# A change to a kernel

A Trainium2 kernel in raw Bass. Each change is traced through the code before it is run; then its result is given, and at the end why.

## The kernel

This version passes the check below. Parts that the changes do not touch are left out, as marked.

~~~python
from contextlib import ExitStack
import concourse.bass as bass
from concourse import mybir
F32 = mybir.dt.float32
F32R = mybir.dt.float32r
I32 = mybir.dt.int32
ALU = mybir.AluOpType
ACT = mybir.ActivationFunctionType
AX_X, AX_XY = mybir.AxisListType.X, mybir.AxisListType.XY
P = 128
MASKED = 1.0e30
EPS = 1.0e-5
ALPHA = 0.2
# ... lines 14 to 25 stand in the diff
    "gru_agg": ("light",), "gru_turn": ("light",), "gru_fin": ("light", "yf"),
    "prep_hh": ("prep",), "prep_ih": ("prep",), "prep_wl": ("prep",), "prep_w3": ("prep",), "prep_mul": ("prep",),
# ... lines 28 to 34 stand in the diff
    if name == "att_xt" and not blocked(*a):
        out.append("light")
    if name == "att_wh":
# ... lines 38 to 50 left out
    if name == "att_norm" and a[0] == "pre" and (a[1] % 2 == 1 or a[1] == 0):
        out.append("x1")
    return out
HALF = """
att_pv(post,-3,1)
# ... lines 56 to 68 stand in the diff
        rel_h1(-2,1)  att_exp(pre,1,0)  gru_turn(-1,1,1)
gru_r(0,0,1)  att_norm(post,-3,1)  rel_y1(-2,1)  att_spread(pre,1,1,0)  att_scores(post,-2,0,0)
# ... lines 71 to 85 stand in the diff
gru_in(-1,2,1)  att_pt(pre,1,1,0)  att_pt(pre,1,1,1)  post_load(-1,0)  gru_n(-1,2,1)  att_norm(pre,1,0)  att_rows(post,-2,1)
        att_spread(post,-2,1,0)
gru_agg(0,1,0)
gru_agg(0,1,1)  att_pv(pre,1,1)  att_exp(pre,1,1)  gru_new(-1,2,1)  att_res(pre,1,1)
gru_hn(0,1,0)
gru_rzh(0,1,0)  gru_fin(-1,0)  att_norm(pre,1,1)  rel_bias(-1,0)
# ... lines 92 to 223 left out
gru_in(-1,2,1)  gru_n(-1,2,1)  rel_y1(-2)  gru_new(-1,2,1)  att_prob(post,-3)  att_pt(post,-3,0)  rel_rest(-2)  gru_fin(-1,0)
        att_pv(post,-3)  gru_norm(-1,0)  post_load(-1)  rel_bias(-1)  rel_norm(-2)  rel_adjt(-1)  att_xt(post,-2)
        rel_mask(-1)  att_exp(post,-3)  att_res(post,-3)  att_wh(post,-2,0)  rel_h1(-1)  att_wh(post,-2,1)
        att_direct(post,-2,0)  att_store(post,-4)  rel_y1(-1)  rel_rest(-1)  att_prob(post,-2)  att_pt(post,-2,0)
        att_pv(post,-2)  att_norm(post,-3)  rel_norm(-1)  att_xt(post,-1)  att_exp(post,-2)  att_store(post,-3)
        att_res(post,-2)  att_wh(post,-1,0)  att_wh(post,-1,1)  att_direct(post,-1,0)  att_norm(post,-2)  att_prob(post,-1)
        att_pt(post,-1,0)  att_pv(post,-1)  att_exp(post,-1)  att_store(post,-2)  att_res(post,-1)  att_norm(post,-1)
        att_store(post,-1)
# ... lines 232 to 237 stand in the diff
    for word in text.split():
        name, args = word[:-1].split("(")
        steps.append((name,) + tuple(a if a in ("pre", "post") else int(a) for a in args.split(",") if a))
    return steps
def placed(step, t, halves):
    name, a = step[0], step[1:]
    kind, a = (a[:1], a[1:]) if name.startswith("att") else ((), a)
    k = t + a[0]
    if name.startswith("gru"):
# ... lines 247 to 253 stand in the diff
    def from_end(step):
        name, a = step[0], step[1:]
        at = 1 if name.startswith("att") else 0
        return (name,) + a[:at] + (a[at] + (halves if name.startswith("gru") else 2 * halves - 2),) + a[at + 1:]
    first, last = steps_of(FIRST), [from_end(s) for s in steps_of(LAST)]
# ... lines 259 to 273 left out
def bass_gnn_stack(nc, x, adj, L0_gnn_W, L0_gnn_a_src, L0_gnn_a_dst, L1_gnn_weight, L1_gnn_w_ih,
                   L1_gnn_w_hh, L1_gnn_b_ih, L1_gnn_b_hh, L2_gnn_adj, L2_gnn_weight, L2_gnn_bias,
                   L3_gnn_W, L3_gnn_a, out):
    B, N, D = x.shape
    R = L2_gnn_weight.shape[0]
    H0, F0 = L0_gnn_a_src.shape
    C = D // P
    G3 = 3 * D
    NL = L1_gnn_weight.shape[0]
    HALVES, UNITS = B // 4 + 1, B // 2
    assert N == P and C == 2 and B % 8 == 0 and HALVES >= 10 and R == 4 and NL == 3
    order = program_order(HALVES)
# ... lines 286 to 290 left out
    with ExitStack() as ctx:
        def sb(name, shape, dt=F32):
            return ctx.enter_context(nc.sbuf_tensor(name, shape, dt))
        def sem(name):
            return ctx.enter_context(nc.semaphore(name))
        psum = ctx.enter_context(nc.psum_tensor("psum", [P, 8, 512], F32))
        ident = sb("ident", [P, P])
# ... lines 298 to 313 left out
        with ExitStack() as early:
# ... lines 315 to 323 left out
            parts = [tmp(f"part{i}", [P, B // SCANS, N], I32) for i in range(SLOTS["scan"])]
        g_hn = [sb(f"g_hn{c}", [P, 512]) for c in range(2)]
        g_r, g_n = sb("g_r", [P, 512]), sb("g_n", [P, 512])
# ... lines 327 to 333 stand in the diff
        y_t[1] = sb("y_t1", [P, 2, D])
        x3 = [sb(f"x3{i}", [P, 2, D]) for i in range(SLOTS["x3"])]
        out_t, last_hn = sb("out_t", [P, 2, D]), sb("last_hn", [P, 2 * D])
        last_cells = [sb(f"last_{what}0", [P, 2, P]) for what in ("scores", "turned")]
        x1[0], ht[0], y_t[0] = sb("x10", [P, 4, D]), sb("ht0", [P, C, 4 * P]), sb("y_t0", [P, 2, D])
        adj_i = [sb(f"adj_i{i}", [P, 2, P], I32) for i in range(2)]
        xs = [sb(f"x_blocks{i}", [P, C, 2 * P]) for i in range(SLOTS["xs"])]
# ... lines 341 to 345 left out
        moments = [sb(f"moments{i}", [P, 2, 2]) for i in range(4)]
# ... lines 347 to 353 stand in the diff
        edges = [sb(f"edges{b}", [P, 4, P]) for b in range(2)]
        ht_h = [sb(f"ht_h{b}", [P, C, 4 * P], F32R) for b in range(2)]
        ht_l = [sb(f"ht_l{b}", [P, C, 4 * P], F32R) for b in range(2)]
        hn = sb("hn", [P, 4, D])
# ... lines 358 to 363 stand in the diff
                self.w_h, self.w_l = w_h, w_l
                cells = heads if heads > 1 else 2
                self.pen = [sb(f"{name}_pen{i}", [P, 2, P]) for i in range(SLOTS[kind + "_pen"])]
# ... lines 367 to 374 left out
                self.kept = [nc.dram_tensor(f"{name}_kept{i}", (2, heads, P), F32, kind="Internal").ap() for i in range(2)]
                self.xt_psum = sem("%s_xt_psum" % name)
                self.xt_high = sem("%s_xt_high" % name)
# ... lines 378 to 395 left out
                self.y_ready = sem("%s_y_ready" % name)
# ... lines 397 to 410 stand in the diff
        s_hr_ps, s_hr, s_yr_ps, s_yr = sem("hr_psum"), sem("hr_ready"), sem("rest_psum"), sem("rest_added")
        s_x3, s_outn, s_out = sem("x3_ready"), sem("out_ready"), sem("out_stored")
# ... lines 413 to 420 left out
        s_rested = sem("relations_added")
# ... lines 422 to 430 left out
        s_part = [sem(f"part_loaded{i}") for i in range(SLOTS["scan"])]
        s_scan, s_top, s_top_ps, s_others = sem("parts_scanned"), sem("tops_joined"), sem("top_turned"), sem("others_ready")
        block = ctx.enter_context(nc.Block())
        LIGHT, PREP = psum[:, 0:4, :], psum[:, 4:8, :]
        PIECES = [s for s in order if s[0] in ("prep_hh", "prep_ih", "prep_wl", "prep_w3", "prep_mul")]
        def prepped(eng, *step):
            eng.wait_ge(s_prep_lo, PIECES.index(step) + 1)
# ... lines 438 to 463 left out
        def ring(resource, *step):
            n = uses[(resource,) + step]
            return n % SLOTS[resource], n // SLOTS[resource]
# ... lines 467 to 472 stand in the diff
        def scores_slot(kind, u, q):
            return slot(kind + "_t", "att_spread" if u in ROWED[kind] else "att_direct", kind, u, q)
# ... lines 475 to 477 left out
        def after(eng, semaphore, value):
            if value > 0:
                eng.wait_ge(semaphore, value)
        def stand(eng):
            eng.sem_inc(s_stood, 1)
        def last_read(resource, name, *a):
            if name.startswith("att"):
                kind, u, q = a[0], a[1], a[2] if len(a) > 2 else 0
                L = LAY[kind]
                return {
                    ("light", "att_xt"): (L.xt_low, u + 1), ("light", "att_wh"): (L.wh_ready, 2 * u + q + 1),
                    ("rows", "att_rows"): (L.rows_kept, u in ROWED[kind] and 64 * (rowed(kind, u) + 1)),
                    ("light", "att_direct"): (L.shifted, scores_done(L, u, q)), (kind + "_t", "att_direct"): (L.pt_psum, L.qs * u + q + 1),
                    ("light", "att_pt"): (L.pt_ready, L.qs * u + q + 1), ("light", "att_pv"): (L.hn_ready, u + 1),
                    ("xt", "att_xt"): (L.wh_psum, 2 * u + 2), ("wh", "att_wh"): (L.pv_psum, u + 1),
                    (kind + "_t", "att_spread"): (L.pt_psum, L.qs * u + q + 1), (kind + "_pt", "att_pt"): (L.pv_psum, u + 1),
                    (kind + "_hn", "att_pv"): (L.y_ready, u + 1),
# ... lines 495 to 511 stand in the diff
                }[resource, name], a[0] + 1
            if name == "gru_load":
                return s_edges, a[0] + 1
            if name == "gru_turn0":
                return s_ht0_l, 2 * a[0] + a[1] + 1
            if name == "gru_agg":
# ... lines 518 to 528 left out
        def take(eng, resource, *step):
            n = uses[(resource,) + step]
            if n >= SLOTS[resource]:
                eng.wait_ge(*last_read(resource, *takers[resource][n - SLOTS[resource]]))
            return n % SLOTS[resource]
# ... lines 534 to 537 left out
        def t_slots(kind, u):
            return [(scores_slot(kind, u, q if kind == "pre" else 0), h if kind == "pre" else q, q, h)
                    for q in range(2) for h in range(LAY[kind].heads)]
        @block.sync
        def _(sp):
# ... lines 543 to 558 stand in the diff
            def load_first():
                sp.dma_start(w0_raw[:], L0_gnn_W.rearrange("(c p) o -> p c o", p=P)).then_inc(s_w0, 16)
            def load_hh():
                sp.dma_start(hh_raw[:], L1_gnn_w_hh.rearrange("(m p) d -> p m d", p=P)).then_inc(s_hh, 16)
            def load_ih():
                sp.dma_start(ih_raw[:], L1_gnn_w_ih.rearrange("(m p) d -> p m d", p=P)).then_inc(s_ih, 16)
            def load_wl():
                sp.dma_start(wl_raw[:], L1_gnn_weight.rearrange("l (c p) e -> p l c e", p=P)).then_inc(s_wl, 16)
            def load_rest():
                sp.dma_start(w3_raw[:], L3_gnn_W.rearrange("(o p) i -> p o i", p=P)).then_inc(s_rest, 16)
                sp.dma_start(wr1_raw[:], L2_gnn_weight[0].rearrange("(c p) o -> p c o", p=P)).then_inc(s_rest, 16)
                sp.dma_start(wrs[:], L2_gnn_weight[1:R].rearrange("r (c p) o -> p r c o", p=P)).then_inc(s_rest, 16)
            def scan(n):
                i = take(sp, "scan", "scan", n)
                size = B // SCANS
                sp.dma_start(parts[i][:], adj[n * size:(n + 1) * size].rearrange("g n m -> n g m")).then_inc(s_part[i], 16)
            def att_rows(kind, u):
                L, i = LAY[kind], slot("rows", "att_rows", kind, u)
                n = rowed(kind, u)
                sp.wait_ge(L.rows_ready, n + 1)
                for spread in L.spread:
                    after(sp, spread, 16 * (n - 1))
                for b in range(P // TURN):
                    rows = score_rows[i][(b + 1) * TURN - L.heads:(b + 1) * TURN]
                    sp.dma_start(L.kept[n % 2][:, :, b * TURN:(b + 1) * TURN].rearrange("q h n -> h q n"), rows).then_inc(L.rows_kept, 16)
            def att_spread(kind, u, q):
                L, i = LAY[kind], rowed(kind, u) % 2
                ti = take(sp, kind + "_t", "att_spread", kind, u, q)
                sp.wait_ge(L.rows_kept, 64 * (rowed(kind, u) + 1))
                n = L.heads if kind == "pre" else 2
# ... lines 589 to 595 stand in the diff
            mm, turn = nc.tensor.matmul, nc.tensor.transpose
            any_other = None
# ... lines 598 to 601 left out
            def flag():
                i = take(pe, "light", "flag")
                pe.wait_ge(s_top, 1)
                turn(LIGHT[0:1, i, 0:P], top[:], ident[:]).then_inc(s_top_ps, 1)
# ... lines 606 to 643 left out
            def att_xt(kind, u):
# ... lines 645 to 647 left out
                if kind == "pre":
                    if u == 0:
                        pe.wait_ge(s_id, 1)
                    xi, rounds = ring("x", "pre_load", u)
                    pe.wait_ge(s_x[xi], 16 * (rounds + 1))
                    src = x_in[xi]
                else:
                    pe.wait_ge(s_x3, u + 1)
# ... lines 656 to 659 left out
                last.then_inc(L.xt_psum, 1)
            def att_wh(kind, u, q):
# ... lines 662 to 669 left out
            def att_direct(kind, u, q):
# ... lines 671 to 678 left out
            def att_pt(kind, u, q):
                L, i = LAY[kind], take(pe, "light", "att_pt", kind, u, q)
                cells = [s for s in t_slots(kind, u) if kind == "post" or s[2] == q]
                pe.wait_ge(L.prob, 2 * L.heads * u + (L.heads * (q + 1) if kind == "pre" else 2))
                for k, (ti, at, _, _) in enumerate(cells):
                    last = turn(LIGHT[:, i, k * P:(k + 1) * P], L.scores[ti][:, at, :], ident[:])
                last.then_inc(L.pt_psum, 1)
            def att_pv(kind, u):
                L, i = LAY[kind], take(pe, "light", "att_pv", kind, u)
                w = slot("wh", "att_wh", kind, u, 0)
                pe.wait_ge(L.pt_ready, L.qs * (u + 1))
                for q in range(2):
                    for h in range(L.heads):
                        pi = slot(kind + "_pt", "att_pt", kind, u, q if kind == "pre" else 0)
                        at = (q * L.heads + h) * L.f
# ... lines 694 to 705 stand in the diff
                    for q in range(2):
                        last = mm(dst[:, (2 * c + q) * P:(2 * c + q + 1) * P], x2[b][:, at + q, c * P:(c + 1) * P], mask[:, q, :], start=True, stop=True)
                return last
            def rel_h1(u):
                i = take(pe, "light", "rel_h1", u)
                pe.wait_ge(s_x2, u + 1)
                pe.wait_ge(s_mt1, u + 1)
                neighbours(LIGHT[:, i, :], u, mt1).then_inc(s_h1_ps, 1)
            def rel_y1(u):
# ... lines 715 to 723 left out
            def rel_rest(u):
# ... lines 725 to 727 left out
                with pe.If(any_other > 0):
                    for r in range(2, R + 1):
                        n = (R - 1) * u + r - 1
                        pe.wait_ge(s_mtr, n)
                        if r > 2:
                            pe.wait_ge(s_yr, n + -1)
                        neighbours(LIGHT[:, i, :], u, mtr).then_inc(s_hr_ps, 1)
# ... lines 735 to 746 left out
            def gru_agg(k, l, c):
                i = take(pe, "light", "gru_agg", k, l, c)
                if l == 0:
                    pe.wait_ge(s_x1, units(k)[-1] + 1)
                    pe.wait_ge(s_edges, k + 1)
# ... lines 752 to 766 left out
            def gru_hn(k, l, c):
# ... lines 768 to 775 left out
            def gru_rzh(k, l, c):
                after(pe, s_r, half_of_turn(k, l, c) - 1)
                accumulate(R_PS[:, nodes_of(k)], gate_terms(rows_of(0, c), whh_h, whh_l, ht_h[k % 2], ht_l[k % 2], nodes_of(k)), True, False)
                after(pe, s_z, half_of_turn(k, l, c) - 1)
                accumulate(Z_PS[:, nodes_of(k)], gate_terms(rows_of(1, c), whh_h, whh_l, ht_h[k % 2], ht_l[k % 2], nodes_of(k)), True, False)
# ... lines 781 to 784 left out
            def gru_z(k, l, c):
                accumulate(Z_PS[:, nodes_of(k)], gate_terms(rows_of(1, c), wc_h[:, l], wc_l[:, l], ag_h, ag_l, nodes_of(k)), False, True).then_inc(s_pz, 1)
            def gru_in(k, l, c):
                after(pe, s_t2, half_of_turn(k, l, c) - 1)
                accumulate(IN_PS[:, nodes_of(k)], gate_terms(rows_of(2, c), wc_h[:, l], wc_l[:, l], ag_h, ag_l, nodes_of(k)), True, True).then_inc(s_pi, 1)
# ... lines 790 to 795 left out
            def gru_turn(k, l, hf):
                pe.wait_ge(s_hnew, half_of_turn(k, l, 1))
                turn_back(take(pe, "light", "gru_turn", k, l, hf), k, hf, s_nd_ps)
            def gru_fin(k, hf):
                pe.wait_ge(s_hnew, half_of_turn(k, NL - 1, 1))
# ... lines 801 to 807 stand in the diff
        def _(act):
            f = nc.scalar.activation
# ... lines 810 to 822 left out
            def prep_first():
                act.wait_ge(s_w0, 16)
                f(w0_h[:, :, 0:D], w0_raw[:], ACT.Copy).then_inc(s_first_hi, 1)
                act.wait_ge(s_first_pr, 4)
                f(w0_h[:, :, D:D + 2 * H0], aug0[:], ACT.Copy).then_inc(s_first_hi, 1)
            def prep_last():
                act.wait_ge(s_rest, 48)
                f(wr1_h[:], wr1_raw[:], ACT.Copy).then_inc(s_last_hi, 1)
                prepped(act, "prep_w3")
                f(w3_h[:, :, 0:D], w3T[:], ACT.Copy).then_inc(s_last_hi, 1)
                act.wait_ge(s_last_pr, 4)
                f(w3_h[:, :, D:D + 2], aug3[:], ACT.Copy).then_inc(s_last_hi, 1)
            def high(dst, src, *step, scale=1.0):
                act.wait_ge(s_prep_ps, PIECES.index(step) + 1)
                f(dst, src, ACT.Copy, scale=scale).then_inc(s_prep_hi, 1)
# ... lines 838 to 844 left out
            def prep_w3():
                high(w3T[:, 0, :], PREP[:, slot("prep", "prep_w3"), 0:D], "prep_w3")
            def prep_mul(l, j):
                i = slot("prep", "prep_mul", l, j)
                high(columns(wc_h[:, l], j), bank_columns(i, j), "prep_mul", l, j)
            def att_xt(kind, u):
# ... lines 851 to 860 stand in the diff
                L, i = LAY[kind], slot("light", "att_wh", kind, u, q)
                if q == 0:
                    take(act, "wh", "att_wh", kind, u, 0)
                w = slot("wh", "att_wh", kind, u, 0)
                act.wait_ge(L.wh_psum, 2 * u + q + 1)
                f(wh[w][:, q, 0:L.cols], LIGHT[:, i, 0:L.cols], ACT.Copy).then_inc(L.wh_ready, 1)
            def att_direct(kind, u, q):
# ... lines 868 to 870 left out
                act.wait_ge(L.sc_psum, DIRECT[kind].index((u, q)) + 1)
# ... lines 872 to 875 left out
            def att_scores(kind, u, q):
                L = LAY[kind]
                w = slot("wh", "att_wh", kind, u, 0)
                ti = slot(kind + "_t", "att_spread", kind, u, q)
                act.wait_ge(L.spread[q], 16 * (rowed(kind, u) + 1))
                cells = [(q, h) for h in range(L.heads)] if kind == "pre" else [(0, 0), (1, 0)]
                for k, (g, h) in enumerate(cells):
                    f(L.scores[ti][:, k, :], L.scores[ti][:, k, :], ACT.Identity, bias=wh[w][:, g, D + h:D + h + 1]).then_inc(L.shifted, 1)
            def att_prob(kind, u):
                L = LAY[kind]
                after(act, L.inv_ready, u)
                for ti, at, q, h in t_slots(kind, u):
                    if at == 0:
                        act.wait_ge(L.masked, L.qs * u + (q if L.qs == 2 else 0) + 1)
                    f(L.scores[ti][:, at, :], L.scores[ti][:, at, :], ACT.Exp, bias=L.low[ti][:, at:at + 1], scale=-1.0,
                      accum_out=L.sum[:, q, h:h + 1]).then_inc(L.prob, 1)
            def att_pt(kind, u, q):
                if kind == "pre" and q == 1:
                    return
                L, i = LAY[kind], slot("light", "att_pt", kind, u, q)
                pi = take(act, kind + "_pt", "att_pt", kind, u, q)
                act.wait_ge(L.pt_psum, L.qs * u + q + 1)
                n = L.heads if kind == "pre" else 2
                f(L.turned[pi][:, 0:n, :].rearrange("p h n -> p (h n)"), LIGHT[:, i, 0:n * P], ACT.Copy).then_inc(L.pt_ready, 1)
            def att_exp(kind, u):
                L = LAY[kind]
# ... lines 902 to 912 stand in the diff
                act.wait_ge(s_h1_ps, u + 1)
                f(h1_h[:].rearrange("p c n -> p (c n)"), LIGHT[:, i, :], ACT.Copy).then_inc(s_h1h, 1)
            def rel_rest(u):
                i = slot("light", "rel_rest", u)
                with act.If(any_other > 0):
                    for r in range(2, R + 1):
                        act.wait_ge(s_hr_ps, (R - 1) * u + r - 1)
                        f(hr_t[:].rearrange("p c n -> p (c n)"), LIGHT[:, i, :], ACT.Copy).then_inc(s_hr, 1)
            def gru_turn0(k, c):
                i = slot("light", "gru_turn0", k, c)
                act.wait_ge(s_turn_ps, 2 * k + c + 1)
                f(ht[k % 2][:, c, nodes_of(k)], LIGHT[:, i, nodes_of(k)], ACT.Copy).then_inc(s_ht0, 1)
            def gru_agg(k, l, c):
                i = slot("light", "gru_agg", k, l, c)
                if c == 0:
                    take(act, "agg", "gru_agg", k, l, c)
                act.wait_ge(s_ag_ps, half_of_turn(k, l, c))
                f(ag_h[:, c, nodes_of(k)], LIGHT[:, i, nodes_of(k)], ACT.Copy).then_inc(s_ag_h, 1)
            def gru_hn(k, l, c):
                if k == 0 and l == 0:
                    act.wait_ge(s_bias, 4)
                act.wait_ge(s_ph, half_of_turn(k, l, c))
                after(act, s_n, half_of_turn(k, l, c) - 2)
                f(g_hn[c][:, nodes_of(k)], HN_PS[:, nodes_of(k)], ACT.Identity, bias=bias_hn[:, c:c + 1]).then_inc(s_hnb, 1)
# ... lines 937 to 940 left out
            def gru_z(k, l, c):
                act.wait_ge(s_pz, half_of_turn(k, l, c))
                f(g_z[c][:, nodes_of(k)], Z_PS[:, nodes_of(k)], ACT.Tanh, bias=bias_rz[:, 2 + c:3 + c], scale=0.5).then_inc(s_z, 1)
            def gru_n(k, l, c):
                act.wait_ge(s_t2, half_of_turn(k, l, c))
                after(act, s_hnew, half_of_turn(k, l, c) - 1)
                f(g_n[:, nodes_of(k)], g_hn[c][:, nodes_of(k)], ACT.Tanh, bias=bias_in[:, c:c + 1]).then_inc(s_n, 1)
            def gru_turn(k, l, hf):
                i = slot("light", "gru_turn", k, l, hf)
                if hf == 0 or k == 0:
                    take(act, "nodes", "gru_turn", k, l, hf)
                act.wait_ge(s_nd_ps, turned_back(k, l, hf))
                f(hn[:, 2 * hf:2 * hf + 2, :].rearrange("p q d -> p (q d)"), LIGHT[:, i, :], ACT.Copy).then_inc(s_nd, 1)
# ... lines 954 to 958 left out
            def rel_norm(u):
                take(act, "x3", "rel_norm", u)
                scale_rows(2, u, x3[slot("x3", "rel_norm", u)], s_x3)
            def gru_norm(k, hf):
                u = 2 * k - 1 + hf
                after(act, s_rested, u - 3)
                scale_rows(3, u, x2[k % 2][:, 2 * hf:2 * hf + 2, :], s_x2)
            def att_store(kind, u):
                act.wait_ge(s_outn, u + 1)
# ... lines 968 to 974 stand in the diff
        def _(dve):
            tt, stt, ts = nc.vector.tensor_tensor, nc.vector.scalar_tensor_tensor, nc.vector.tensor_scalar
# ... lines 977 to 981 left out
            def scan(n):
                i, rounds = ring("scan", "scan", n)
                dve.wait_ge(s_part[i], 16 * (rounds + 1))
                nc.vector.tensor_reduce(tops[:, n:n + 1], parts[i][:], AX_XY, ALU.max).then_inc(s_scan, 1)
            def flag():
# ... lines 987 to 989 left out
                nc.vector.tensor_reduce(topT[:], LIGHT[0:1, slot("light", "flag"), 0:P], AX_X, ALU.max).then_inc(s_top, 1)
                dve.wait_ge(s_top, 2)
                ts(others[:], topT[:], 2.0, None, ALU.is_ge).then_inc(s_others, 1)
# ... lines 993 to 1019 left out
            def prep_hh(j):
                i = slot("prep", "prep_hh", j)
                dve.wait_ge(s_prep_hi, PIECES.index(("prep_hh", j)) + 1)
                stt(columns(whh_l, j), bank_columns(i, j), 1.0 if j < C else 0.5, columns(whh_h, j).bitcast(F32),
                    ALU.mult, ALU.subtract).then_inc(s_prep_lo, 1)
            def rest(dst, src, *step):
                dve.wait_ge(s_prep_hi, PIECES.index(step) + 1)
# ... lines 1027 to 1033 left out
            def prep_mul(l, j):
                i = slot("prep", "prep_mul", l, j)
                dve.wait_ge(s_prep_hi, PIECES.index(("prep_mul", l, j)) + 1)
                tt(columns(wc_l[:, l], j), bank_columns(i, j), columns(wc_h[:, l], j).bitcast(F32), ALU.subtract).then_inc(s_prep_lo, 1)
            def prep_bias():
                dve.wait_ge(s_rows, 80)
                tt(bias_rz[:], bi[:, 0:4], bh[:, 0:4], ALU.add).then_inc(s_bias, 1)
                ts(bias_hn[:], bh[:, 4:6], 0.5, None, ALU.mult).then_inc(s_bias, 1)
                nc.vector.tensor_copy(bias_in[:], bi[:, 4:6]).then_inc(s_bias, 1)
                dve.wait_ge(s_bias, 1)
                ts(bias_rz[:], bias_rz[:], 0.5, None, ALU.mult).then_inc(s_bias, 1)
# ... lines 1045 to 1052 stand in the diff
                    src = LIGHT[:, slot("light", "att_xt", kind, u), :]
                dve.wait_ge(L.xt_high, u + 1)
                tt(xt_l[:].rearrange("p c n -> p (c n)"), src, xt_h[:].rearrange("p c n -> p (c n)").bitcast(F32),
                   ALU.subtract).then_inc(L.xt_low, 1)
            def att_rows(kind, u):
# ... lines 1058 to 1061 left out
                nc.vector.transpose(score_rows[r][:], wh[w][:, :, end - TURN:end]).then_inc(L.rows_ready, 1)
            def att_scores(kind, u, q):
# ... lines 1064 to 1070 left out
                dve.wait_ge(L.pen_ready, u + 1)
# ... lines 1072 to 1079 left out
            def att_pt(kind, u, q):
                if kind == "post" or q == 0:
                    return
                L, i = LAY[kind], slot("light", "att_pt", kind, u, q)
                pi = take(dve, kind + "_pt", "att_pt", kind, u, q)
                dve.wait_ge(L.pt_ready, 2 * u + 1)
                dve.wait_ge(L.pt_psum, 2 * u + q + 1)
                nc.vector.tensor_copy(L.turned[pi][:].rearrange("p h n -> p (h n)"), LIGHT[:, i, :]).then_inc(L.pt_ready, 1)
            def att_pv(kind, u):
# ... lines 1089 to 1097 left out
            def row_moments(yi, uses):
# ... lines 1099 to 1104 left out
                if yi >= 2:
                    dve.wait_ge(s_mom[yi], uses * 2 + 2)
                    ts(shift[yi][:], moments[yi][:, :, 0], -1.0, None, ALU.mult).then_inc(s_minus[yi], 1)
# ... lines 1108 to 1112 left out
            def att_res(kind, u):
# ... lines 1114 to 1122 left out
            def att_norm(kind, u):
                yi = Y_OF[kind]
                if kind == "pre":
                    k, at = half_of(u), 2 * place_of(u)
                    if u == units(k)[0]:
                        take(dve, "x1", "att_norm", kind, u)
                    normalise(yi, u, x1[k % 3][:, at:at + 2, :], s_x1)
# ... lines 1130 to 1135 stand in the diff
                tt(h1_l[:].rearrange("p c n -> p (c n)"), LIGHT[:, i, :], h1_h[:].rearrange("p c n -> p (c n)").bitcast(F32),
                   ALU.subtract).then_inc(s_h1l, 1)
            def rel_y1(u):
                i = slot("light", "rel_y1", u)
                take(dve, "yr", "rel_y1", u)
# ... lines 1141 to 1143 left out
                tt(y_t[yi][:], LIGHT[:, i, :].rearrange("p (q d) -> p q d", q=2), x2_b[:], ALU.add).then_inc(s_rel_y, 1)
            def rel_rest(u):
                i = slot("light", "rel_rest", u)
                dve.wait_ge(s_rel_y, u + 1)
                stand(dve)
                with dve.If(any_other > 0):
                    for r in range(2, R + 1):
                        n = (R - 1) * u + r - 1
                        dve.wait_ge(s_yr_ps, n)
                        tt(y_t[2][:], LIGHT[:, i, :].rearrange("p (q d) -> p q d", q=2), y_t[2][:], ALU.add).then_inc(s_yr, 1)
                        dve.wait_ge(s_yr, n)
                        stand(dve)
                dve.sem_inc(s_rested, 1)
                row_moments(2, u)
            def gru_turn0(k, c):
# ... lines 1159 to 1162 left out
                tt(ht_l[k % 2][:, c, nodes_of(k)], LIGHT[:, i, nodes_of(k)], ht_h[k % 2][:, c, nodes_of(k)].bitcast(F32), ALU.subtract).then_inc(s_ht0_l, 1)
            def gru_agg(k, l, c):
                i = slot("light", "gru_agg", k, l, c)
                dve.wait_ge(s_ag_h, half_of_turn(k, l, c))
                tt(ag_l[:, c, nodes_of(k)], LIGHT[:, i, nodes_of(k)], ag_h[:, c, nodes_of(k)].bitcast(F32), ALU.subtract).then_inc(s_ag_l, 1)
            def gru_z(k, l, c):
                dve.wait_ge(s_hnb, half_of_turn(k, l, c))
                dve.wait_ge(s_r, half_of_turn(k, l, c))
                stt(g_hn[c][:, nodes_of(k)], g_r[:, nodes_of(k)], 1.0, g_hn[c][:, nodes_of(k)], ALU.add, ALU.mult).then_inc(s_t1, 1)
            def gru_in(k, l, c):
                n = half_of_turn(k, l, c)
                dve.wait_ge(s_t1, n)
                dve.wait_ge(s_pi, n)
                tt(g_hn[c][:, nodes_of(k)], IN_PS[:, nodes_of(k)], g_hn[c][:, nodes_of(k)], ALU.add).then_inc(s_t2, 1)
            def gru_new(k, l, c):
                n = half_of_turn(k, l, c)
                dve.wait_ge(s_d, n)
                dve.wait_ge(s_z, n)
                stt(ht[k % 2][:, c, nodes_of(k)], g_z[c][:, nodes_of(k)], 1.0, ht[k % 2][:, c, nodes_of(k)], ALU.add, ALU.mult).then_inc(s_e, 1)
                dve.wait_ge(s_e, n)
                dve.wait_ge(s_n, n)
                stt(ht[k % 2][:, c, nodes_of(k)], ht[k % 2][:, c, nodes_of(k)], 0.5, g_n[:, nodes_of(k)], ALU.mult, ALU.add).then_inc(s_hnew, 1)
            def gru_split(k, l):
                dve.wait_ge(s_hnew, half_of_turn(k, l, 1))
                nc.vector.tensor_copy(ht_h[k % 2][:, :, nodes_of(k)], ht[k % 2][:, :, nodes_of(k)]).then_inc(s_ht_h, 1)
            def gru_fin(k, hf):
                i = slot("light", "gru_fin", k, hf)
                take(dve, "yf", "gru_fin", k, hf)
                yi = 3
                dve.wait_ge(s_fin_ps, 2 * k + hf)
                tt(y_t[yi][:], LIGHT[:, i, :].rearrange("p (q d) -> p q d", q=2), x1[k % 3][:, 2 * hf:2 * hf + 2, :], ALU.add).then_inc(s_fin_y, 1)
                dve.wait_ge(s_fin_y, 2 * k + hf)
# ... lines 1195 to 1201 stand in the diff
        @block.gpsimd
        def _(pool):
            ts, tt = nc.gpsimd.tensor_scalar, nc.gpsimd.tensor_tensor
            any_other = None
            nc.gpsimd.memset(ident[:], 0.0).then_inc(s_id0, 1)
# ... lines 1207 to 1214 left out
                any_other = pool.value_load(others[0:1, 0:1], min_val=0, max_val=1)
            def load(u, kind):
# ... lines 1217 to 1226 stand in the diff
            def one_over_deviation(yi, uses):
                pool.wait_ge(s_mom[yi], uses * 2 + 2)
                stand(pool)
                ts(rstd[yi][:], moments[yi][:, :, 1], EPS, None, ALU.add).then_inc(s_eps[yi], 1)
# ... lines 1231 to 1235 left out
                    tt(shift[yi][:], shift[yi][:], rstd[yi][:], ALU.mult).then_inc(s_shift[yi], 1)
            def rel_mask(u):
# ... lines 1238 to 1244 stand in the diff
                        n = (R - 1) * u + r - 1
                        if r > 2:
                            pool.wait_ge(s_hr_ps, n + -1)
# ... lines 1248 to 1254 stand in the diff
                take(pool, "x2s", "rel_bias", u)
                b, at = half_of(u) % 2, 2 * place_of(u)
# ... lines 1257 to 1260 left out
            def gru_load(k):
                pool.wait_ge(s_adjg, 16 * (k + 1))
                if k >= 2:
                    pool.wait_ge(s_ag_ps, half_of_turn(k - 2, NL - 1, 1))
                stand(pool)
                ts(edges[k % 2][:, graphs(k), :], adj_g[:, graphs(k), :], 0, 1, ALU.is_equal, ALU.is_lt).then_inc(s_edges, 1)
            def gru_split(k, l):
                pool.wait_ge(s_ht_h, 2 * k + l + 1)
                tt(ht_l[k % 2][:, :, nodes_of(k)], ht[k % 2][:, :, nodes_of(k)], ht_h[k % 2][:, :, nodes_of(k)].bitcast(F32), ALU.subtract).then_inc(s_ht_l, 1)
            def gru_n(k, l, c):
                n = half_of_turn(k, l, c)
                pool.wait_ge(s_n, n)
                tt(ht[k % 2][:, c, nodes_of(k)], ht[k % 2][:, c, nodes_of(k)], g_n[:, nodes_of(k)], ALU.subtract).then_inc(s_d, 1)
# ... lines 1274 to 1296 left out
~~~

## The check

Each version is built for the chip and then run in the instruction-level simulator with its race detector on. The run must end, and the outputs must be finite and agree with the reference within bounds. A version can fail by a data race, a semaphore race, a deadlock, NaN or inf, wrong values, a read of memory that it has not written, or a refusal by the build. The simulator fills memory that was never written with NaN and refuses most reads of bytes that still belong to an earlier tile. The race detector takes semaphore waits and drains, with what follows from them, as order. Queue order serves between TensorE's matmuls and transposes, except in the row-tile case below; on another engine it does not order a compute instruction's write after an earlier compute instruction's read, whatever the distance. It also counts as data races, when nothing orders them, two engines on one PSUM bank and 32-partition quadrant, reads included; two matmuls from different row tiles of one tiling mode into one bank and quadrant; and two Pool instructions in which different Q7 cores both read or both write the same 16 partitions, the cores being counted from each operand's start partition. A wait on an engine's compute instruction covers its earlier compute instructions. Most reads of SBUF or PSUM bytes last written under another tensor's name are refused, padding included.

## Change 1, to the kernel above

~~~diff
--- before.py
+++ after.py
@@ -14,12 +14,12 @@
 SLOTS = {"light": 4, "adj": 2, "x": 2, "xt": 1, "wh": 2,
          "pre_pen": 1, "rows": 2, "pre_t": 2, "pre_pt": 2, "pre_hn": 1, "pre_y": 1,
          "post_pen": 2, "post_t": 1, "post_pt": 1, "post_hn": 1, "post_y": 1, "x2s": 1, "h1": 1, "mt": 1, "adjt": 2, "x3": 2, "xs": 2,
-         "adjg": 1, "nodes": 1, "agg": 1, "prep": 4, "scan": 3, "adjf": 1, "out": 1, "yr": 1, "yf": 1, "x1": 3}
+         "adjg": 1, "nodes": 1, "agg": 1, "prep": 4, "scan": 3, "adjb": 1, "out": 1, "yr": 1, "yf": 1, "x1": 3}
 TAKES = {
-    "pre_load": ("adj", "x", "pre_pen"), "post_load": ("adj", "post_pen", "adjf"),
-    "att_xt": ("xt",), "x_blocks": ("xs",), "att_direct": ("light",),
+    "pre_load": ("adj", "x", "pre_pen"), "post_load": ("adj", "post_pen", "adjb"),
+    "att_xt": ("xt",), "x_blocks": ("xs",), "x3_blocks": ("xs",), "att_direct": ("light",),
     "att_pt": ("light",), "att_pv": ("light",),
-    "rel_adjt": ("light", "adjt"), "rel_bias": ("x2s",), "rel_mask": ("mt",),
+    "rel_adjt": ("adjt",), "rel_bias": ("x2s",), "rel_mask": ("mt",),
     "rel_h1": ("light", "h1"), "rel_y1": ("light", "yr"),
     "rel_rest": ("light",), "rel_norm": ("x3",),
     "gru_load": ("adjg",), "gru_turn0": ("light",),
@@ -28,7 +28,7 @@
     "scan": ("scan",), "flag": ("light",),
 }
 def blocked(kind, u):
-    return kind == "pre" and u >= BLOCKED
+    return u >= BLOCKED if kind == "pre" else u < POST_BLOCKED
 def takes(step):
     name, a = step[0], step[1:]
     out = list(TAKES.get(name, ()))
@@ -56,13 +56,13 @@
 gru_z(-1,1,1)  att_exp(post,-3,1)
 gru_in(-1,1,1)
 gru_agg(0,0,0)
-gru_agg(0,0,1)  att_spread(pre,1,0,0)  att_spread(pre,1,0,1)  att_store(post,-3,0)  rel_norm(-2,0)  att_res(post,-3,1)
-        att_scores(pre,1,0,0)  att_scores(pre,1,0,1)  pre_load(1,1)
+gru_agg(0,0,1)  att_spread(pre,1,0,0)  att_spread(pre,1,0,1)  att_store(post,-3,0)  rel_norm(-2,0)  x3_keep(-2,0)  att_res(post,-3,1)
+        att_scores(pre,1,0,0)  att_scores(pre,1,0,1)  pre_load(1,1)  x3_blocks(-2,0)
 gru_hn(0,0,0)
-gru_rzh(0,0,0)  gru_n(-1,1,1)  att_xt(post,-2,0)
+gru_rzh(0,0,0)  gru_n(-1,1,1)
 gru_r(0,0,0)  att_prob(pre,1,0)  rel_adjt(-2,1)
 gru_z(0,0,0)
-gru_in(0,0,0)
+gru_in(0,0,0)  att_xt(post,-2,0)
 gru_hn(0,0,1)  att_pt(pre,1,0,0)  att_wh(post,-2,0,0)  gru_new(-1,1,1)  gru_split(-1,1)  att_pt(pre,1,0,1)
         att_wh(post,-2,0,1)  att_rows(post,-2,0)  att_spread(post,-2,0,0)  att_xt(pre,1,1)  rel_mask(-2,1)  gru_n(0,0,0)
 gru_rzh(0,0,1)  gru_turn(-1,1,0)  att_pv(pre,1,0)  gru_new(0,0,0)  att_wh(pre,1,1,0)  att_wh(pre,1,1,1)  att_rows(pre,1,1)
@@ -71,15 +71,16 @@
 gru_z(0,0,1)  rel_rest(-2,1)
 gru_in(0,0,1)
 gru_agg(-1,2,0)  att_prob(post,-2,0)  att_res(pre,1,0)  att_store(post,-3,1)  gru_n(0,0,1)  rel_norm(-2,1)
+        x3_keep(-2,1)
 gru_agg(-1,2,1)
-gru_hn(-1,2,0)  att_pt(post,-2,0,0)
-gru_rzh(-1,2,0)  att_xt(post,-2,1)  gru_new(0,0,1)  gru_split(0,0)  att_pv(post,-2,0)  att_spread(pre,1,1,1)
+gru_hn(-1,2,0)  att_pt(post,-2,0,0)  x3_blocks(-2,1)
+gru_rzh(-1,2,0)  gru_new(0,0,1)  gru_split(0,0)  att_pv(post,-2,0)  att_spread(pre,1,1,1)
         att_scores(pre,1,1,0)  att_scores(pre,1,1,1)
 gru_r(-1,2,0)
-gru_z(-1,2,0)  att_wh(post,-2,1,0)  att_wh(post,-2,1,1)  att_exp(post,-2,0)  att_prob(pre,1,1)  x_blocks(2,0)  pre_load(2,0)
+gru_z(-1,2,0)  att_exp(post,-2,0)  att_prob(pre,1,1)  att_xt(post,-2,1)  x_blocks(2,0)  pre_load(2,0)
         gru_n(-1,2,0)
 gru_in(-1,2,0)
-gru_hn(-1,2,1)  gru_turn(0,0,0)  gru_turn(0,0,1)  gru_load(1)
+gru_hn(-1,2,1)  gru_turn(0,0,0)  gru_turn(0,0,1)  gru_load(1)  att_wh(post,-2,1,0)  att_wh(post,-2,1,1)
 gru_rzh(-1,2,1)  att_res(post,-2,0)  gru_new(-1,2,0)
 gru_r(-1,2,1)
 gru_z(-1,2,1)
@@ -232,6 +233,7 @@
 """
 SCANS = 32
 BLOCKED = 6
+POST_BLOCKED = 59
 TURN = 32
 def steps_of(text):
     steps = []
@@ -247,7 +249,7 @@
         gone = name in ("gru_turn", "gru_fin", "gru_norm") and (k, a[-1]) in ((0, 0), (halves - 1, 1))
         return [] if gone or not 0 <= k < halves else [(name, k) + a[1:]]
     u = 2 * k - 1 + a[1]
-    if name == "x_blocks" and not blocked("pre", u):
+    if name == "x_blocks" and not blocked("pre", u) or name in ("x3_keep", "x3_blocks") and not blocked("post", u):
         return []
     return [(name,) + kind + (u,) + a[2:]] if 0 <= u < 2 * halves - 2 else []
 def program_order(halves):
@@ -327,7 +329,7 @@
         g_z = [sb(f"g_z{c}", [P, 512]) for c in range(2)]
         x2 = [sb(f"x2{b}", [P, 4, D]) for b in range(2)]
         ht = [None, sb("ht1", [P, C, 4 * P])]
-        adj_t = [sb(f"adj_t{i}", [P, 2 * P]) for i in range(SLOTS["adjt"])]
+        adj_t = [sb(f"adj_t{i}", [P, 2 * P], I32) for i in range(SLOTS["adjt"])]
         hr_t = sb("hr_t", [P, C, 2 * P])
         y_t = [None, None] + [sb(f"y_t{i}", [P, 2, D]) for i in (2, 3)]
         x1 = [None] + [sb(f"x1{i}", [P, 4, D]) for i in (1, 2)]
@@ -347,7 +349,7 @@
         rstd = [sb(f"rstd{i}", [P, 2]) for i in range(4)]
         shift = {i: sb(f"shift{i}", [P, 2]) for i in (2, 3)}
         x2_b = sb("x2_b", [P, 2, D])
-        adj_f = sb("adj_f", [P, 2, P])
+        adj_b = sb("adj_b", [P, 2 * P], I32)
         mt1, mtr = sb("mt1", [P, 2, P]), sb("mtr", [P, 2, P])
         h1_h, h1_l = sb("h1_h", [P, C, 2 * P], F32R), sb("h1_l", [P, C, 2 * P], F32R)
         adj_g = sb("adj_g", [P, 4, P], I32)
@@ -358,6 +360,7 @@
         ag_h, ag_l = sb("ag_h", [P, C, 4 * P], F32R), sb("ag_l", [P, C, 4 * P], F32R)
         score_rows = [sb(f"score_rows{i}", [P, 2, TURN]) for i in range(SLOTS["rows"])]
         Y_OF = {"pre": 0, "post": 1}
+        x3_kept = [nc.dram_tensor(f"x3_kept{i}", (2, P, D), F32, kind="Internal").ap() for i in range(2)]
         class Layer:
             def __init__(self, kind, name, heads, w_h, w_l):
                 self.heads, self.f, self.cols, self.qs = heads, D // heads, D + 2 * heads, 2 if heads > 1 else 1
@@ -397,14 +400,15 @@
                 self.pen_ready = sem("%s_pen_ready" % name)
         LAY = {"pre": Layer("pre", "first", H0, w0_h, w0_l), "post": Layer("post", "last", 1, w3_h, w3_l)}
         s_x = [sem(f"x_loaded{i}") for i in range(2)]
+        s_x3_kept = sem("x3_kept_landed")
         s_xs, s_xturned = [sem(f"x_blocks_loaded{i}") for i in range(2)], sem("x_turned")
         s_adj = [sem(f"adj_loaded{i}") for i in range(2)]
-        s_adjg, s_edges, s_adjf = sem("adjg_loaded"), sem("edges_ready"), sem("adjf_ready")
+        s_adjg, s_edges, s_adjb = sem("adjg_loaded"), sem("edges_ready"), sem("adj_blocks_loaded")
         s_stats, s_mom, s_eps, s_rstd = ([sem(f"{n}{i}") for i in range(4)]
                                          for n in ("stats_ready", "moments_ready", "eps_added", "rstd_ready"))
         s_minus, s_shift = ({i: sem(f"{n}{i}") for i in (2, 3)} for n in ("minus_ready", "shift_ready"))
         s_x1, s_x2 = sem("x1_ready"), sem("x2_ready")
-        s_adjt_ps, s_adjt, s_mt1, s_mtr = sem("adjt_psum"), sem("adjt_ready"), sem("mask1_ready"), sem("maskr_ready")
+        s_adjt, s_mt1, s_mtr = sem("adjt_ready"), sem("mask1_ready"), sem("maskr_ready")
         s_x2b = sem("x2_biased")
         s_h1_ps, s_h1h, s_h1l = sem("h1_psum"), sem("h1_high"), sem("h1_low")
         s_y_ps, s_rel_y = sem("rel_psum"), sem("rel_y_ready")
@@ -467,6 +471,7 @@
         def slot(resource, *step):
             return ring(resource, *step)[0]
         ROWED = {kind: [s[2] for s in order if s[:2] == ("att_rows", kind)] for kind in ("pre", "post")}
+        TURNED = [s[1:] for s in order if s[0] == "att_xt" and blocked(*s[1:])]
         DIRECT = {kind: [s[2:] for s in order if s[:2] == ("att_direct", kind)] for kind in ("pre", "post")}
         def rowed(kind, u):
             return ROWED[kind].index(u)
@@ -495,17 +500,17 @@
                     ("pre_y", "att_exp"): (s_x1, u + 1), ("post_y", "att_exp"): (s_outn, u + 1),
                     ("out", "att_norm"): (s_out, 16 * (u + 1)), ("x1", "att_norm"): (s_fin_y, units(half_of(u))[-1] + 1),
                 }[resource, name]
-            if name == "x_blocks":
-                return s_xturned, a[0] - BLOCKED + 1
+            if name in ("x_blocks", "x3_blocks"):
+                return s_xturned, TURNED.index(("pre" if name == "x_blocks" else "post", a[0])) + 1
             if name == "pre_load":
                 return {"adj": (LAY["pre"].pen_ready, a[0] + 1), "x": (LAY["pre"].min_ready, a[0] + 1),
                         "pre_pen": (LAY["pre"].masked, 2 * a[0] + 2)}[resource]
             if name == "post_load":
-                return {"adj": (LAY["post"].pen_ready, a[0] + 1), "adjf": (s_adjt_ps, a[0] + 1),
+                return {"adj": (LAY["post"].pen_ready, a[0] + 1), "adjb": (s_adjt, a[0] + 1),
                         "post_pen": (LAY["post"].masked, a[0] + 1)}[resource]
             if name.startswith("rel"):
                 return {
-                    ("light", "rel_adjt"): s_adjt, ("adjt", "rel_adjt"): s_rested, ("x2s", "rel_bias"): s_rel_y,
+                    ("adjt", "rel_adjt"): s_rested, ("x2s", "rel_bias"): s_rel_y,
                     ("mt", "rel_mask"): s_h1_ps, ("light", "rel_h1"): s_h1l, ("h1", "rel_h1"): s_y_ps,
                     ("light", "rel_y1"): s_rel_y, ("yr", "rel_y1"): s_x3, ("light", "rel_rest"): s_rested,
                     ("x3", "rel_norm"): LAY["post"].min_ready,
@@ -543,16 +548,32 @@
             def load_adj(name, u):
                 i = take(sp, "adj", name, u)
                 sp.dma_start(adj_i[i][:], adj[2 * u:2 * u + 2].rearrange("g n m -> n g m")).then_inc(s_adj[i], 16)
+            def post_load(u):
+                load_adj("post_load", u)
+                take(sp, "adjb", "post_load", u)
+                blocks = adj[2 * u:2 * u + 2].rearrange("g (b i) (f j) -> f i (g b) j", i=TURN, j=TURN)
+                for f in range(P // TURN):
+                    sp.dma_start(adj_b[f * TURN:(f + 1) * TURN].rearrange("i (m j) -> i m j", j=TURN), blocks[f]).then_inc(s_adjb, 16)
             def pre_load(u):
                 load_adj("pre_load", u)
                 i = take(sp, "x", "pre_load", u)
                 sp.dma_start(x_in[i][:], x[2 * u:2 * u + 2].rearrange("g n d -> n g d")).then_inc(s_x[i], 16)
+            def load_blocks(i, blocks):
+                for f in range(P // TURN):
+                    sp.dma_start(xs[i][f * TURN:(f + 1) * TURN].rearrange("i c (m j) -> i c m j", j=TURN),
+                                 blocks[f].rearrange("i c g b j -> i c (g b) j")).then_inc(s_xs[i], 16)
+            def x3_keep(u):
+                sp.wait_ge(s_x3, u + 1)
+                after(sp, LAY["post"].xt_high, u - 1)
+                sp.dma_start(x3_kept[u % 2].rearrange("g n d -> n g d"), x3[slot("x3", "rel_norm", u)][:]).then_inc(s_x3_kept, 16)
+            def x3_blocks(u):
+                i = take(sp, "xs", "x3_blocks", u)
+                sp.wait_ge(s_x3_kept, 16 * (u + 1))
+                load_blocks(i, x3_kept[u % 2].rearrange("g (b i) (c f j) -> f i c g b j", i=TURN, f=P // TURN, j=TURN))
             def x_blocks(u):
                 i = take(sp, "xs", "x_blocks", u)
-                blocks = x[2 * u:2 * u + 2].rearrange("g (b i) (c f j) -> c f i g b j", i=TURN, f=P // TURN, j=TURN)
-                for c in range(C):
-                    for g in range(P // TURN):
-                        sp.dma_start(xs[i][g * TURN:(g + 1) * TURN, c, :], blocks[c, g].rearrange("i g b j -> i (g b) j")).then_inc(s_xs[i], 16)
+                blocks = x[2 * u:2 * u + 2].rearrange("g (b i) (c f j) -> f i c g b j", i=TURN, f=P // TURN, j=TURN)
+                load_blocks(i, blocks)
             def gru_load(k):
                 take(sp, "adjg", "gru_load", k)
                 sp.dma_start(adj_g[:, graphs(k), :], adj[2 * units(k)[0]:2 * units(k)[-1] + 2].rearrange("g n m -> n g m")).then_inc(s_adjg, 16)
@@ -589,7 +610,7 @@
                 kept = L.kept[i][q:q + 1].rearrange("a h n -> a (h n)") if kind == "pre" else L.kept[i].rearrange("q h n -> h (q n)")
                 sp.dma_start(L.scores[ti][:, 0:n, :].rearrange("p h n -> p (h n)"), kept.broadcast_to([P, n * P])).then_inc(L.spread[q], 16)
             walk(sp, {"att_rows": att_rows, "att_spread": att_spread, "load_first": load_first, "load_hh": load_hh, "load_ih": load_ih, "load_wl": load_wl, "load_rest": load_rest,
-                      "scan": scan, "pre_load": pre_load, "x_blocks": x_blocks, "post_load": lambda u: load_adj("post_load", u), "gru_load": gru_load})
+                      "scan": scan, "pre_load": pre_load, "x_blocks": x_blocks, "x3_keep": x3_keep, "x3_blocks": x3_blocks, "post_load": post_load, "gru_load": gru_load})
             sp.wait_ge(s_out, 16 * UNITS)
         @block.tensor
         def _(pe):
@@ -694,12 +715,6 @@
                         last = mm(LIGHT[:, i, at:at + L.f], L.turned[pi][:, h if kind == "pre" else q, :],
                                   wh[w][:, q, h * L.f:(h + 1) * L.f], start=True, stop=True)
                 last.then_inc(L.pv_psum, 1)
-            def rel_adjt(u):
-                i = take(pe, "light", "rel_adjt", u)
-                pe.wait_ge(s_adjf, u + 1)
-                for q in range(2):
-                    last = turn(LIGHT[:, i, q * P:(q + 1) * P], adj_f[:, q, :], ident[:])
-                last.then_inc(s_adjt_ps, 1)
             def neighbours(dst, u, mask):
                 b, at = half_of(u) % 2, 2 * place_of(u)
                 for c in range(C):
@@ -801,7 +816,7 @@
                 turn_back(take(pe, "light", "gru_fin", k, hf), k, hf, s_fin_ps)
             walk(pe, {"learn": learn, "flag": flag, "prep_hh": prep_hh, "prep_ih": prep_ih, "prep_wl": prep_wl,
                       "prep_w3": prep_w3, "prep_mul": prep_mul, "att_xt": att_xt, "att_wh": att_wh, "att_direct": att_direct, "att_pt": att_pt, "att_pv": att_pv,
-                      "rel_adjt": rel_adjt, "rel_h1": rel_h1, "rel_y1": rel_y1, "rel_rest": rel_rest,
+                      "rel_h1": rel_h1, "rel_y1": rel_y1, "rel_rest": rel_rest,
                       "gru_turn0": gru_turn0, "gru_agg": gru_agg, "gru_hn": gru_hn, "gru_rzh": gru_rzh, "gru_r": gru_r,
                       "gru_z": gru_z, "gru_in": gru_in, "gru_turn": gru_turn, "gru_fin": gru_fin})
         @block.scalar
@@ -851,10 +866,10 @@
                 L = LAY[kind]
                 take(act, "xt", "att_xt", kind, u)
                 if blocked(kind, u):
-                    act.wait_ge(s_xturned, u - BLOCKED + 1)
+                    act.wait_ge(s_xturned, TURNED.index((kind, u)) + 1)
                     src = xt_f[:].rearrange("p c n -> p (c n)")
                 else:
-                    act.wait_ge(L.xt_psum, u + 1)
+                    act.wait_ge(L.xt_psum, u + 1 if kind == "pre" else u - POST_BLOCKED + 1)
                     src = LIGHT[:, slot("light", "att_xt", kind, u), :]
                 f(xt_h[:].rearrange("p c n -> p (c n)"), src, ACT.Copy).then_inc(L.xt_high, 1)
             def att_wh(kind, u, q):
@@ -902,11 +917,6 @@
                 take(act, kind + "_y", "att_exp", kind, u)
                 act.wait_ge(L.hn_ready, u + 1)
                 f(y_t[Y_OF[kind]][:].rearrange("p q d -> p (q d)"), L.hn[:], ACT.Exp).then_inc(L.ex_ready, 1)
-            def rel_adjt(u):
-                i = slot("light", "rel_adjt", u)
-                ai = take(act, "adjt", "rel_adjt", u)
-                act.wait_ge(s_adjt_ps, u + 1)
-                f(adj_t[ai][:], LIGHT[:, i, 0:2 * P], ACT.Copy).then_inc(s_adjt, 1)
             def rel_h1(u):
                 i = slot("light", "rel_h1", u)
                 take(act, "h1", "rel_h1", u)
@@ -968,7 +978,7 @@
                 act.dma_start(out[2 * u:2 * u + 2].rearrange("g n d -> n g d"), out_t[:]).then_inc(s_out, 16)
             walk(act, {"learn": learn, "prep_first": prep_first, "prep_last": prep_last, "prep_hh": prep_hh, "prep_ih": prep_ih,
                        "prep_wl": prep_wl, "prep_w3": prep_w3, "prep_mul": prep_mul, "att_store": att_store, "att_xt": att_xt, "att_wh": att_wh, "att_direct": att_direct, "att_scores": att_scores, "att_prob": att_prob, "att_pt": att_pt, "att_exp": att_exp,
-                       "rel_adjt": rel_adjt, "rel_h1": rel_h1, "rel_rest": rel_rest,
+                       "rel_h1": rel_h1, "rel_rest": rel_rest,
                        "gru_turn0": gru_turn0, "gru_agg": gru_agg, "gru_hn": gru_hn, "gru_r": gru_r, "gru_z": gru_z,
                        "gru_n": gru_n, "gru_turn": gru_turn, "rel_norm": rel_norm, "gru_norm": gru_norm})
         @block.vector
@@ -1045,8 +1055,8 @@
             def att_xt(kind, u):
                 L = LAY[kind]
                 if blocked(kind, u):
-                    i, rounds = ring("xs", "x_blocks", u)
-                    dve.wait_ge(s_xs[i], 128 * (rounds + 1))
+                    i, rounds = ring("xs", "x_blocks" if kind == "pre" else "x3_blocks", u)
+                    dve.wait_ge(s_xs[i], 64 * (rounds + 1))
                     nc.vector.transpose(xt_f[:], xs[i][:]).then_inc(s_xturned, 1)
                     src = xt_f[:].rearrange("p c n -> p (c n)")
                 else:
@@ -1130,6 +1140,10 @@
                 else:
                     take(dve, "out", "att_norm", kind, u)
                     normalise(yi, u, out_t, s_outn)
+            def rel_adjt(u):
+                ai = take(dve, "adjt", "rel_adjt", u)
+                dve.wait_ge(s_adjb, 64 * (u + 1))
+                nc.vector.transpose(adj_t[ai][:], adj_b[:]).then_inc(s_adjt, 1)
             def rel_h1(u):
                 i = slot("light", "rel_h1", u)
                 dve.wait_ge(s_h1h, u + 1)
@@ -1195,7 +1209,7 @@
                 row_moments(3, 2 * k - 1 + hf)
             walk(dve, {"learn": learn, "scan": scan, "flag": flag, "prep_first": prep_first, "prep_last": prep_last, "prep_hh": prep_hh,
                        "prep_ih": prep_ih, "prep_wl": prep_wl, "prep_w3": prep_w3, "prep_mul": prep_mul, "prep_bias": prep_bias, "att_xt": att_xt, "att_rows": att_rows, "att_scores": att_scores, "att_direct": att_scores, "att_pt": att_pt, "att_pv": att_pv,
-                       "att_res": att_res, "att_norm": att_norm, "rel_h1": rel_h1, "rel_y1": rel_y1,
+                       "att_res": att_res, "att_norm": att_norm, "rel_adjt": rel_adjt, "rel_h1": rel_h1, "rel_y1": rel_y1,
                        "rel_rest": rel_rest, "gru_turn0": gru_turn0,
                        "gru_agg": gru_agg, "gru_z": gru_z, "gru_in": gru_in, "gru_new": gru_new, "gru_split": gru_split,
                        "gru_fin": gru_fin})
@@ -1217,10 +1231,6 @@
                 L = LAY[kind]
                 i, rounds = ring("adj", kind + "_load", u)
                 pool.wait_ge(s_adj[i], 16 * (rounds + 1))
-                if kind == "post":
-                    take(pool, "adjf", "post_load", u)
-                    stand(pool)
-                    nc.gpsimd.tensor_copy(adj_f[:], adj_i[i][:]).then_inc(s_adjf, 1)
                 pi = take(pool, kind + "_pen", kind + "_load", u)
                 stand(pool)
                 ts(L.pen[pi][:], adj_i[i][:], 0, MASKED, ALU.is_le, ALU.mult).then_inc(L.pen_ready, 1)
@@ -1238,7 +1248,7 @@
                 take(pool, "mt", "rel_mask", u)
                 pool.wait_ge(s_adjt, u + 1)
                 stand(pool)
-                ts(mt1[:].rearrange("p q n -> p (q n)"), adj_t[slot("adjt", "rel_adjt", u)][:], 1.0, None, ALU.is_equal).then_inc(s_mt1, 1)
+                ts(mt1[:].rearrange("p q n -> p (q n)"), adj_t[slot("adjt", "rel_adjt", u)][:], 1, None, ALU.is_equal).then_inc(s_mt1, 1)
             def rel_rest(u):
                 with pool.If(any_other > 0):
                     for r in range(2, R + 1):
@@ -1248,7 +1258,7 @@
                         else:
                             pool.wait_ge(s_h1_ps, u + 1)
                         stand(pool)
-                        ts(mtr[:].rearrange("p q n -> p (q n)"), adj_t[slot("adjt", "rel_adjt", u)][:], float(r), None, ALU.is_equal).then_inc(s_mtr, 1)
+                        ts(mtr[:].rearrange("p q n -> p (q n)"), adj_t[slot("adjt", "rel_adjt", u)][:], r, None, ALU.is_equal).then_inc(s_mtr, 1)
                     pool.wait_ge(s_hr_ps, n)
                 one_over_deviation(2, u)
             def rel_bias(u):
~~~

### Trace

1. The diff, hunk by hunk.
   - SLOTS/TAKES: tag `adjf` becomes `adjb`; `x3_blocks` joins `xs`; `rel_adjt` drops `light`.
   - `blocked`: post units below 59 now count as blocked.
   - HALF text: `x3_keep` and `x3_blocks` are added; `att_xt(post,..)` and `att_wh(post,-2,1,..)` move later.
   - `placed`: the x3 steps exist only for blocked post units.
   - Buffers: `adj_t` becomes I32; `adj_f` becomes `adj_b` I32, same bytes; two DRAM `x3_kept` are added.
   - Semaphores: `s_x3_kept` in, `s_adjt_ps` out, `s_adjf` replaced by `s_adjb`.
   - `TURNED` is added and `last_read` is altered for the new tags.
   - SP: `post_load`, `load_blocks`, `x3_keep`, `x3_blocks`; four DMAs per block load, not eight.
   - PE and ACT lose `rel_adjt`; ACT `att_xt` counts change.
   - DVE: `att_xt` waits 64 per round; a new `rel_adjt` transposes `adj_b`.
   - Pool loses the copy to `adj_f`; mask comparisons use integer scalars.

2. Does the block layout give the same values? DVE transposes 32×32 blocks. `adj_b[f*32+i, (g*4+b)*32+j]` holds `adj[g, b*32+i, f*32+j]`. After the transpose, `adj_t[f*32+j, g*128+b*32+i]` holds that element, so the partition is m and the column is (g,n). The old PE turn of `adj_f[:, q, :]` gave the same. For x3, `xs[f*32+i, c, (g*4+b)*32+j]` holds `x3[g, b*32+i, c*128+f*32+j]`, and its transpose puts feature c*128+f*32+j on partition f*32+j. Both match.

3. Are the regroupings legal? For adjacency, g steps 16384 and b steps 4096 with count 4, so `(g b)` merges. For x and x3_kept, g steps 32768 and b 8192, which also merges. The source of one `load_blocks` DMA is then [32,2,8,32], with steps 256, 128, 8192, 1: c and m do not merge. The old code issued one DMA per c, with three source dims. The Trainium skill does not say how many dims a DMA operand may have. The innermost run is 32 contiguous fp32 and dim 0 alone moves partitions, so the printed rules are kept; a builder limit on dims remains a risk.

4. The `xs` counts: four DMAs times 16 is 64, and DVE waits `64 * (rounds + 1)`. Round 0 wants 64, round 1 wants 128. Can a later load in the same slot fill the count early? `take` waits `s_xturned` for the taker two before, so the earlier load has landed and been read. That also closes the write after read on `xs`.

5. Does the ring stall? The visible HALF takes per trip x3_blocks(-2,0), x3_blocks(-2,1), x_blocks(2,0); the other x_blocks is in left-out lines. If it follows x_blocks(2,0), x3_blocks(-2,1) waits the read of the previous pre load, `att_xt(pre,1,1)`, listed earlier in the same trip. x_blocks(2,0) waits the read at `att_xt(post,-2,0)`, earlier too. The remaining pre load would wait `att_xt(post,-2,1)`, also earlier. x3_blocks(-2,0) waits the previous trip's `att_xt(pre,2,0)`, whose scores are spread before it. No cycle appears. At the ends, absent steps only shorten the ring.

6. `x3_kept` traffic: `x3_keep(u)` waits `s_x3 >= u+1`, then DVE/ACT progress through `xt_high >= u-1`. At u=0 and 1 there is no earlier user; at u=2 one increment means unit 0's `xt_high`, which followed `s_xturned`, which followed the whole `s_xs` load. So buffer 0 is free. At u=58 it is 57, unit 56. `x3_blocks(u)` waits `16 * (u + 1)` on SP before the next keep is issued, so two keeps never share the count in flight. The DMA page of the Trainium skill demands the full increment before a dependent DMA is issued; this wait is it.

7. Can ACT overwrite `x3[slot]` while the keep reads it? `rel_norm(u+2)` takes on the post `min_ready` of u. The post path of u runs through wh, `xt_high`, `s_xturned`, `s_xs` and the SP wait on `s_x3_kept`. The line that increments `min_ready` is left out; by its place in the chain it follows `att_pv`.

8. `xt_f` on DVE: could a transpose overwrite it before the previous `tt` has read it? ACT's read is covered by DVE's own wait on `xt_high`. For DVE's own read, queue order does not serve. Between att_xt(post,-2,0) and att_xt(pre,1,1) stand att_wh and `att_rows(post,-2,0)`; the rows need `wh`, written by ACT after PE used `xt_l`. Between att_xt(pre,1,1) and att_xt(post,-2,1) stands `att_rows(pre,1,1)`. After the latter stands `att_rows(post,-2,1)`, before the next pre unit. The rows wait itself is among left-out lines, but its source requires it.

9. `xt_h`/`xt_l`: ACT's `take` waits `wh_psum` `2*u+2` of the previous taker. The moved att_wh(post,-2,1) still precedes the next visible att_xt, so the take closes.

10. Unblocked post units 59 onward: ACT waits `u - POST_BLOCKED + 1`, so 59 wants 1 and 63 wants 5. That needs PE to skip blocked units; its opening lines are left out, and the pre path already needs the same skip. LAST has no printed x3 step, so its units must be at least 59; with 64 units the final five are 59 to 63. B is not printed, but 59 fits that split.

11. `adj_b`: SP takes on `s_adjt`, incremented by the DVE transpose that read it; the first load waits nothing. DVE waits `64 * (u + 1)`: 64, 128, and so on. post_load(-1,0) at trip t is unit 2t-3, and rel_adjt(-2,1), unit 2t-4, is listed earlier. In LAST, rel_rest(-2) precedes post_load(-1), so unit -2's adjacency was turned. No stall.

12. `adj_t` reuse: DVE's `take` waits `s_rested` of u-2. That sequencer increment follows DVE's wait on `s_rel_y`, whose chain passes PE's wait on `s_mt1`; under the If, `s_yr` follows PE's wait on `s_mtr`. Pool's reads are thus done. Pool reads after `s_adjt >= u+1`. I32 input with scalars 1 and r mirrors the legal form of `ts(L.pen...)`, and small integers are exact.

13. Of the removed waits, PE's on `s_adjf` and ACT's on `s_adjt_ps` guarded only `adj_f`, the light bank and `adj_t`. `gru_norm` keeps its own `s_rested` wait. Light loses two kinds of takers consistently, through TAKES and `blocked`. Semaphore and SBUF totals do not grow.

14. Weighing: no printed line leaves an access unordered. The riskiest new access is the DMA read of `x3_kept` after its write, closed by `sp.wait_ge(s_x3_kept, 16 * (u + 1))`. The residual doubt is the four-dim source of `load_blocks` in the build. The forecast is a pass.

Verdict before the run: it passes the check (chance of passing: 73 in 100).

### Result

The version passed the check. It also gave the right result on a Trainium2 chip.

## Why change 1 passed

A near version deadlocked:

~~~text
DeadlockException: Deadlock detected!
simulate(): machine quiescent with 33 timeline(s) still parked — deadlock:
  core 0 I-21084: parked on SemWait { wait: SyncWait { sync_type: semaphore, id: 125, ant_name: Some("last_xt_low"), wait_mode: sem_ge_imm, wait_value: Some(60), wait_reg: None }, receive_overhead_ns: 29 }
  core 0 I-2968: parked on SemWait { wait: SyncWait { sync_type: semaphore, id: 178, ant_name: Some("adjt_ready"), wait_mode: sem_ge_imm, wait_value: Some(62), wait_reg: None }, receive_overhead_ns: 0 }
[cut]
~~~

From that version to this one:

~~~diff
--- before.py
+++ after.py
@@ -870,5 +870,5 @@
                     src = xt_f[:].rearrange("p c n -> p (c n)")
                 else:
-                    act.wait_ge(L.xt_psum, u + 1)
+                    act.wait_ge(L.xt_psum, u + 1 if kind == "pre" else u - POST_BLOCKED + 1)
                     src = LIGHT[:, slot("light", "att_xt", kind, u), :]
                 f(xt_h[:].rearrange("p c n -> p (c n)"), src, ACT.Copy).then_inc(L.xt_high, 1)
~~~

The easiest place to break was the first post unit after the blocked run. `blocked` returns `u < POST_BLOCKED`, with 59. Blocked units go through `xt_f` on the Vector engine, so TensorE turns post units, and increments `L.xt_psum`, only from unit 59 on. The semaphore then counts from 1, not from 60. The line `act.wait_ge(L.xt_psum, u + 1 if kind == "pre" else u - POST_BLOCKED + 1)` asks 1 at unit 59. Pre units are unblocked from 0, so `u + 1` still counts them.

The near version asked 60 at unit 59, a value the few remaining turns never reach. ACT never copies into `xt_h`; `L.xt_high` stays short, so the Vector engine's `tt` into `xt_l` never runs. The message agrees: I-21084 is parked on `last_xt_low` at 60, which is unit 59's `u + 1`. I-2968 wants `adjt_ready` at 62, the transpose of unit 61. Pool's `rel_mask` of unit 61 asks for that value, and so does SP's `take` of `adjb` for `post_load` of unit 62; the message does not say which it is. That transpose now sits on the Vector queue, probably behind the stuck `att_xt`.

The rule comes from the code: a wait must not ask for more than the increments actually issued. TensorE's skip stands in left-out lines; the 60 in the message supports it.

The trace in hindsight. Step 10 decided it: "59 wants 1 and 63 wants 5" is the line by which the two versions differ. Step 10 rested on TensorE's skip, in left-out lines, and on a guess of 64 units; the message's 60 fits unit 59 as the first unblocked one. Step 5 guessed where the other `x_blocks` stands, step 7 leaned on the unseen `min_ready` increment, and step 8 on the unseen rows wait; in the simulator the pass raised no fault there. Step 3's doubt over the source dims of `load_blocks` is settled: the build took them. Step 14 named the `x3_kept` read as riskiest, though the near version broke at step 10's count.

To carry over. When a change moves part of a run of units to another path, recount every semaphore that the old path still increments: a wait indexed by unit must leave out the earlier units that no longer increment it.
